# A change to a kernel

A Trainium2 kernel in raw Bass. Each change is traced through the code before it is run; then its result is given, and at the end why.

## The inputs

The reference program's inputs, by name, type and shape:

~~~text
x: float32 [4, 512, 512]
ctx_2048: float32 [4, 64, 512]
mask_BxSxS2_ff0: float32 [4, 512, 64]
g_xattn: float32 [2]
g_ffn: float32 [2]
L0_xattn_wq: float32 [512, 2048]
L0_xattn_wk: float32 [512, 512]
L0_xattn_wv: float32 [512, 512]
L0_xattn_wo: float32 [2048, 512]
L0_xattn_wk_ctx: float32 [512, 512]
L0_xattn_wv_ctx: float32 [512, 512]
L0_xattn_q_norm_w: float32 [128]
L0_xattn_k_norm_w: float32 [128]
L0_ffn_gate_w: float32 [16, 512]
L0_ffn_w_gate: float32 [16, 512, 352]
L0_ffn_w_up: float32 [16, 512, 352]
L0_ffn_w_down: float32 [16, 352, 512]
L0_ffn_sw_gate: float32 [512, 704]
L0_ffn_sw_up: float32 [512, 704]
L0_ffn_sw_down: float32 [704, 512]
L1_xattn_wq: float32 [512, 512]
L1_xattn_bq: float32 [512]
L1_xattn_wk: float32 [512, 512]
L1_xattn_bk: float32 [512]
L1_xattn_wv: float32 [512, 512]
L1_xattn_bv: float32 [512]
L1_xattn_wo: float32 [512, 512]
L1_xattn_bo: float32 [512]
L1_ffn_w1: float32 [2048, 512]
L1_ffn_g1: float32 [512]
L1_ffn_w2: float32 [2048, 512]
L1_ffn_g2: float32 [512]
L1_ffn_w3: float32 [512, 2048]
L1_ffn_g3: float32 [2048]
~~~

## The kernel

This version passes the check below. Parts that the changes do not touch are left out, as marked.

~~~python
from contextlib import ExitStack
import numpy as np
import concourse.bass as bass
from concourse import mybir
F32 = mybir.dt.float32
F32R = mybir.dt.float32r
BF16 = mybir.dt.bfloat16
F16 = mybir.dt.float16
I32 = mybir.dt.int32
ALU = mybir.AluOpType
ACT = mybir.ActivationFunctionType
AX = mybir.AxisListType
P = 128
B = 4
L = 512
D = 512
KD = D // P
NT = B * L // P
BT = L // P
T = 64
HD = 128
KVH = 4
GH = 4
KEYS = T + L
E = 16
TOPK = 4
I = 352
IS = 704
CAP = 256
EXPERT_TILES = -(-I // P)
H1 = 16
D1 = D // H1
F1 = 2048
# ... lines 34 to 36 left out
BIG = 1536.0
ROUND = 12582912.0 + 0x6600
def low_half(ap):
    return ap.bitcast(F16).rearrange("p (n two) -> p n two", two=2)[:, :, 0]
class Chain:
    def __init__(self, eng, sem):
        self.eng, self.sem, self.before, self.count = eng, sem, 0, 0
    def base(self, before):
        self.before, self.count = before, 0
    def link(self, ins):
        self.count += 1
        ins.then_inc(self.sem, 1)
    def order(self):
        self.eng.wait_ge(self.sem, self.before + self.count)
class Scope:
    def __init__(self, nc, ctx, stage):
        self.nc, self.ctx, self.stage, self.sems = nc, ctx, stage, []
        ctx.callback(self.clear)
    def clear(self):
        self.nc.clear_and_free_semaphores(self.sems)
        self.nc.all_engine_barrier()
    def sb(self, name, shape, dt=F32):
        return self.ctx.enter_context(self.nc.sbuf_tensor(f"{self.stage}_{name}", shape, dt))
    def ps(self, name, shape, dt=F32):
        return self.ctx.enter_context(self.nc.psum_tensor(f"{self.stage}_{name}", shape, dt))
    def sem(self, name):
        self.sems.append(self.nc.alloc_semaphore(f"{self.stage}_{name}"))
        return self.sems[-1]
# ... lines 65 to 70 left out
def attention0_stage(nc, x, ident, tri, gates, xT, x_in, ctx_in, wq_in, wk_in, wv_in, wo_in, wkc_in, wvc_in, qw_in, kw_in, g_xattn, g_ffn,
# ... lines 72 to 95 left out
    NH = GH + 1
# ... lines 97 to 159 left out
    def keys(t):
        return T + P * (t % BT + 1)
    def par(t):
        return t // BT % 2
    with ExitStack() as ctx:
        s_ = Scope(nc, ctx, "a0")
        raw = s_.sb("raw", [P, KD, 512])
        whi = s_.sb("whi", [P, 2, KD, 512], F32R)
        wlo = s_.sb("wlo", [P, 2, KD, 512], F32R)
# ... lines 169 to 171 left out
        sw = {n: s_.sb(f"sin_{n}", [P, BT, 2, HD // 2]) for n in "qk"}
# ... lines 173 to 185 left out
        sq = s_.sb("sq", [P, NH, HD])
# ... lines 187 to 192 left out
        ssc, msc, src = (s_.sb(n, [P, 2, KVH]) for n in ("ssc", "msc", "src"))
# ... lines 194 to 201 left out
        ctx_raw = qa[:].rearrange("p u h d -> p (u h d)")[:, 0:2 * D].rearrange("p (t d) -> p t d", t=2)
        wkv = pw[:].rearrange("p u n -> p (u n)").rearrange("p (k a n) -> p k a n", k=KD, a=2)
        even, odd = (pr[u][:].rearrange("p h n -> p (h n)") for u in range(2))
        ctxT = [home.rearrange("p (k n) -> p k n", k=KD) for home in (even[:, 0:D], tern[:].rearrange("p u n -> p (u n)").bitcast(F32))]
# ... lines 206 to 213 left out
        TR = s_.ps("TR", [P, 2, 512])
        A = s_.ps("A", [P, 2, 512])
        ctx_loaded, tab_loaded, raw_loaded = s_.sem("ctx_loaded"), s_.sem("tab_loaded"), s_.sem("raw_loaded")
# ... lines 217 to 221 left out
        x_loaded = [s_.sem(f"x_loaded{b}") for b in range(B)]
# ... lines 223 to 241 left out
        SPLIT = KEYS // 2
# ... lines 243 to 628 left out
                        sem, count = {"P": (pT_ready, turn(before[2])), "T": (qT_ready, tile), "K": (kT_ready, tile),
                                      "Z": (ctx_copied, tile), "R": (xT_ready, tile), "H": (ck_copied, tile)}[before[0]]
# ... lines 631 to 745 left out
def ffn0_front_stage(nc, x, ident, tri, gates, gate_in, consts, sg_in, su_in, sd_in, ex_raw, ex_loaded, ex_weights,
                     xn_dram, y_dram, ids, slot_weight, xg, gathered):
    IT = [P] * 5 + [IS - 5 * P]
    AT = [sum(IT[:j]) for j in range(len(IT))]
    NI = len(IT)
    R0 = IT[0]
    NE = NT * E
    RING = 4
    NS = CAP // P
# ... lines 755 to 757 left out
    with ExitStack() as ctx:
        s = Scope(nc, ctx, "m")
        gh, gl, uh, ul = (ctx.enter_context(nc.sbuf_tensor(f"m_{q}", [P, KD, IS], F32R, side="right"))
                          for q in ("gh", "gl", "uh", "ul"))
        dh, dl = (s.sb(q, [R0, NI, D], F32R) for q in ("dh", "dl"))
        with ExitStack() as early:
            landing = early.enter_context(nc.sbuf_tensor("m_landing", [P, 2, NI * L], F32))
        midh, midl = (s.sb(q, [P, NI, L], F32R) for q in ("midh", "midl"))
        raw = [landing[:, z, 0:KD * IS].rearrange("p (k n) -> p k n", k=KD) for z in range(2)]
# ... lines 767 to 769 left out
        sil, mid = (s.sb(q, [P, 2, L]) for q in ("sil", "mid"))
# ... lines 771 to 780 left out
        lg, pm, mask, rank, valid, part, pos, eq, tmp, wgt = (s.sb(q, [P, NT, E]) for q in (
            "lg", "pm", "mask", "rank", "valid", "part", "pos", "eq", "tmp", "wgt"))
        half = lg
# ... lines 784 to 789 left out
        ones = s.sb("ones", [P, NE])
        red, inv = s.sb("red", [P, NT]), s.sb("inv", [P, NT])
# ... lines 792 to 800 left out
        DN = s.ps("DN", [P, 2, 512])
        LG = s.ps("LG", [P, 512])
        R = s.ps("R", [P, 512])
        w_loaded = [[s.sem(f"w_loaded{j}{k}") for k in range(KD)] for j in range(2)]
# ... lines 805 to 810 left out
        turned, copied, gw_turned, gw_ready, lg_ready = (s.sem(q) for q in ("turned", "copied", "gw_turned", "gw_ready", "lg_ready"))
        x_hi, x_lo, gu_full, silu_done, mid_done, mid_hi, mid_lo, dn_full, x_done = (s.sem(q) for q in (
            "x_hi", "x_lo", "gu_full", "silu_done", "mid_done", "mid_hi", "mid_lo", "dn_full", "x_done"))
# ... lines 814 to 854 left out
            def _(pool):
                pool.wait_ge(half_ready, 1)
                for i in range(NT):
                    pool.wait_ge(var_ready, i + 1)
                    pool.tensor_tensor(rstd[:, i % 2], veps[:, i % 2], mhalf[:], ALU.pow).then_inc(rstd_ready, 1)
                for r in range(RING):
                    pool.wait_ge(stored[r], 16 * NT // RING)
                pool.wait_ge(ids_ready, 1)
                for e in range(2):
                    for t in range(NS):
                        pool.indirect_dma_start(out=xg[:, e, t], out_offset=None, in_=xn_dram,
                                                in_offset=bass.IndirectOffsetOnAxis(ap=ids[:, NS * e + t:NS * e + t + 1], axis=0)).then_inc(gathered[e], 16)
# ... lines 867 to 1000 left out
                def step(ins):
                    c.link(ins)
                    c.order()
# ... lines 1004 to 1190 left out
    return (side[:, 0:gu].rearrange("p (k n) -> p k n", k=KD), side[:, gu:2 * gu].rearrange("p (k n) -> p k n", k=KD),
            side[:, 2 * gu:2 * gu + EXPERT_TILES * D].rearrange("p (k n) -> p k n", k=EXPERT_TILES))
def load_expert(sp, raw, loaded, e, wg_in, wu_in, wd_in):
    g, up, d = expert_parts(raw)
    for dst, src in ((g, wg_in), (up, wu_in)):
        sp.dma_start(dst, src[bass.ds(e, 1)].rearrange("o (k p) n -> p (o k) n", p=P)).then_inc(loaded, 16)
    wd = wd_in[bass.ds(e, 1)].rearrange("o i n -> (o i) n")
# ... lines 1198 to 1204 stand in the diff
    GU = KD * I
    FULL = 2 * GU + (NI - 1) * D
    TAIL = IT[-1][1]
# ... lines 1208 to 1225 stand in the diff
        dn_full, dn_copied = s.sem("dn_full"), s.sem("dn_copied")
        def pieces(j):
            if j < 2:
                return [(slice(0, P), slice(j * GU, (j + 1) * GU))]
            return [(slice(0, P), slice(2 * GU, FULL)), (slice(0, TAIL), slice(FULL, FULL + D))]
        with nc.Block() as block:
            @block.sync
            def _(sp):
                for e in range(2, E):
                    sp.wait_ge(gu_lo, 2 * (e - 1))
# ... lines 1236 to 1241 stand in the diff
                    return bass.IndirectOffsetOnAxis(ap=ids[:, NS * e + t:NS * e + t + 1], axis=0)
                def gather(e):
                    pool.wait_ge(x_turned, e - 1)
                    for t in range(NS):
                        pool.indirect_dma_start(out=xg[:, e % 2, t], out_offset=None, in_=xn_dram,
                                                in_offset=slots(e, t)).then_inc(gathered[e % 2], 16)
# ... lines 1248 to 1253 left out
                def add(e):
                    if e > 0:
                        pool.wait_ge(added, 16 * NS * e)
                    for t in range(NS):
                        pool.wait_ge(dn_copied, NS * e + t + 1)
                        pool.indirect_dma_start(out=y_dram, out_offset=slots(e, t), in_=eo[:, e % 2, t], in_offset=None,
                                                compute_op=ALU.add).then_inc(added, 16)
                split_lo(0)
                for e in range(E):
                    if e + 2 < E:
                        gather(e + 2)
                    if e + 1 < E:
# ... lines 1266 to 1271 stand in the diff
                def turn(e):
                    pe.wait_ge(gathered[e % 2], 16 * NS * (e // 2 + 1))
                    if e >= 1:
                        pe.wait_ge(x_lo, e)
                    for t in range(NS):
# ... lines 1277 to 1282 stand in the diff
                    gh, uh, dh = expert_parts(whi[u])
                    gl, ul, dl = expert_parts(wlo[u])
                    pe.wait_ge(x_lo, e + 1)
                    for t, (i0, rows) in enumerate(IT):
                        n = NI * e + t
                        if n >= 2:
                            pe.wait_ge(mid_done, n - 1)
                        for side, (wh, wl) in enumerate(((gh, gl), (uh, ul))):
                            if t == 0:
                                pe.wait_ge(gu_lo, 2 * e + side + 1)
                            for k in range(KD):
# ... lines 1294 to 1299 stand in the diff
                    for t in range(NS):
                        if e >= 1:
                            pe.wait_ge(dn_copied, NS * (e - 1) + t + 1)
                        for k, (i0, rows) in enumerate(IT):
                            if t == 0:
                                pe.wait_ge(mid_lo, NI * e + k + 1)
                            tok = slice(t * P, (t + 1) * P)
# ... lines 1307 to 1314 stand in the diff
                        if e >= 2:
                            act.wait_ge(dn_full, NS * (e - 1))
                    for q, cs in pieces(j):
                        last = act.activation(whi[e % 2][q, cs], raw[q, e % 2, cs], ACT.Copy)
                    last.then_inc(whi_ready, 1)
                def split_x(e):
# ... lines 1321 to 1333 left out
                for e in range(E):
                    for t, (i0, rows) in enumerate(IT):
                        n = NI * e + t
                        act.wait_ge(gu_full, n + 1)
                        if n >= 2:
                            act.wait_ge(mid_done, n - 1)
                        act.activation(sil[0:rows, n % 2], GUP[0:rows, n % 2, 0], ACT.Silu).then_inc(silu_done, 1)
                        act.wait_ge(mid_done, n + 1)
                        if t == 0 and e >= 2:
                            act.wait_ge(dn_full, NS * (e - 1))
# ... lines 1344 to 1352 stand in the diff
                    ve.wait_ge(x_hi, e + 1)
                    for t in range(NS):
                        tok = slice(t * P, (t + 1) * P)
                        last = ve.tensor_tensor(xgl[:, e % 2, :, tok], TR[:, t].rearrange("p (k t) -> p k t", k=KD),
                                                xgh[:, e % 2, :, tok].bitcast(F32), ALU.subtract)
                    last.then_inc(x_lo, 1)
                def split_down(e):
                    ve.wait_ge(whi_ready, NW * e + NW)
# ... lines 1361 to 1368 stand in the diff
                        ve.wait_ge(silu_done, n + 1)
                        ve.tensor_tensor(mid[0:rows, n % 2], GUP[0:rows, n % 2, 1], sil[0:rows, n % 2], ALU.mult).then_inc(mid_done, 1)
# ... lines 1371 to 1538 stand in the diff
    DVE_ORDER = "b0 D0 o0 M0 x0 Y0 N0 m0"
    POOL_ORDER = "B0 s0 p0 A0"
    AHEAD = {"PE": {"T": 2, "Q": 1, "K": 1, "S": 0, "P": -1, "V": -1, "U": -2, "Y": -2},
             "ACT": {"c": 3, "v": 3, "q": 2, "i": 1, "k": 1, "e": 0, "t": -1, "O": -1},
             "DVE": {"b": 3, "m": 3, "x": 2, "D": 0, "M": 0, "N": -1, "o": -2, "Y": -2},
             "POOL": {"B": 2, "p": 3, "s": 0, "A": -2}}
# ... lines 1545 to 1552 left out
    with ExitStack() as ctx:
        s_ = Scope(nc, ctx, "a1")
        ident_h = s_.sb("ident_h", [P, P], F16)
        half, mhalf, big = s_.sb("half", [P, 1]), s_.sb("mhalf", [P, 1]), s_.sb("big", [P, 1])
# ... lines 1557 to 1568 left out
        inv = s_.sb("inv", [P, H1 // 2, 2])
# ... lines 1570 to 1582 left out
        const_ready, dve = s_.sem("const_ready"), s_.sem("dve")
# ... lines 1584 to 1589 left out
        biased, x_done, turned = s_.sem("biased"), s_.sem("x_done"), s_.sem("turned")
        with nc.Block() as block:
            @block.sync
            def _(sp):
                prefetch(sp, turned)
            @block.gpsimd
            def _(pool):
                pool.wait_ge(const_ready, 6)
                def do(name, n, s):
                    u = s % 2
                    if name == "B":
                        pool.wait_ge(cx_ready, s + 1)
                        pool.tensor_tensor(x[:, s], x[:, s], gbo[:], ALU.add).then_inc(biased, 1)
                    if name == "p":
                        pool.wait_ge(var_ready, s + 1)
                        if s > 1:
                            pool.wait_ge(m_ready, 2 * (s - 1))
                        pool.tensor_tensor(root[:, u], var[:, u], half[:], ALU.pow).then_inc(root_ready, 1)
                        pool.tensor_tensor(unroot[:, u], var[:, u], mhalf[:], ALU.pow).then_inc(root_ready, 1)
                    if name == "s":
                        pool.wait_ge(max_ready, s + 1)
                        pool.tensor_tensor(p[:, u], p[:, u], pm[:, u].unsqueeze(2).broadcast_to([P, H1, T]), ALU.subtract).then_inc(centred, 1)
                    if name == "A":
                        pool.wait_ge(y_ready, s + 1)
                        pool.wait_ge(biased, s + 1)
                        pool.tensor_tensor(x[:, s], x[:, s], y[:, u], ALU.add).then_inc(x_done, 1)
                walk("POOL", POOL_ORDER, do)
# ... lines 1617 to 1665 left out
                def link(ins):
                    c.link(ins)
                    c.order()
# ... lines 1669 to 1825 left out
        ident_h = s_.sb("ident_h", [P, P], F16)
        big = s_.sb("big", [P, 1])
        half, mhalf, vbias, sbias = s_.sb("half", [P, 1]), s_.sb("mhalf", [P, 1]), s_.sb("vbias", [P, 1]), s_.sb("sbias", [P, 1])
# ... lines 1829 to 1850 left out
        const_ready, dve = s_.sem("const_ready"), s_.sem("dve")
# ... lines 1852 to 1872 left out
            def _(sp):
                out_rows = out.rearrange("b t d -> (b t) d")
                for s in range(NT):
                    sp.wait_ge(x_done, s + 1)
                    sp.dma_start(out_rows[s * P:(s + 1) * P, :], x[:, s]).then_inc(stored, 16)
                sp.wait_ge(stored, 16 * NT)
            @block.gpsimd
            def _(pool):
                pool.wait_ge(const_ready, 10)
                def do(name, n, s):
                    u = s % 2
                    if name == "h":
                        pool.wait_ge(h_ready, NC * s + n + 1)
                        if s > 1:
                            pool.wait_ge(hq_ready, 2 * (s - 2) + n // 2 + 1)
                        pool.tensor_tensor(hg[:, u, part(n)], h[:, u, part(n)], g3[:, part(n)], ALU.mult).then_inc(hg_ready, 1)
                    if name == "y":
                        pool.wait_ge(cx_ready, s + 1)
                        if s > 1:
                            pool.wait_ge(xq_ready, 2 * (s - 2) + n + 1)
                        pool.tensor_tensor(y[:, u, n], cx[:, u], g12[:, n], ALU.mult).then_inc(y_ready, 1)
                    if name == "t":
                        pool.wait_ge(ss_ready, s + 1)
                        pool.tensor_tensor(rooth[:, u], ssum[:, u], half[:], ALU.pow).then_inc(rooth_ready, 1)
                        pool.tensor_tensor(unrooth[:, u], ssum[:, u], mhalf[:], ALU.pow).then_inc(rooth_ready, 1)
                    if name == "p":
                        pool.wait_ge(var_ready, s + 1)
                        pool.tensor_tensor(root[:, u], var4[:, u], half[:], ALU.pow).then_inc(root_ready, 1)
                        pool.tensor_tensor(unroot[:, u], var4[:, u], mhalf[:], ALU.pow).then_inc(root_ready, 1)
                walk(POOL_ORDER, do)
# ... lines 1903 to 1949 left out
                def link(ins):
                    c.link(ins)
                    c.order()
# ... lines 1953 to 1980 left out
                        ve.tensor_scalar(xqT[:, u].rearrange("p k t -> p (k t)"), TB[:, TB_USE["T", s, 0] % 2], BIG, None,
                                         ALU.subtract).then_inc(xq_copied, 1)
# ... lines 1983 to 2048 left out
def build(nc, a, consts, out):
    with ExitStack() as ctx:
        def sb(scope, name, shape, dt=F32):
            return scope.enter_context(nc.sbuf_tensor(name, shape, dt))
        x = sb(ctx, "x_res", [P, NT, D])
        ident = sb(ctx, "ident_f32", [P, P])
        tri = sb(ctx, "tri_f32", [P, P])
        gates = sb(ctx, "gates", [P, 4])
        mean, at = sb(ctx, "mean", [P, 3]), sb(ctx, "at", [P, 3])
        tern_dram = [nc.dram_tensor(f"tern{j}", shape, BF16).ap() for j, shape in enumerate(((F1, D), (F1, D), (D, F1)))]
# ... lines 2059 to 2067 left out
        xn_dram = nc.dram_tensor("xn_rows", (NT * P + CAP, D), F32).ap()
        y_dram = nc.dram_tensor("y_rows", (NT * P + CAP, D), F32).ap()
        bridge, kept = ctx.enter_context(ExitStack()), ctx.enter_context(ExitStack())
        added = ctx.enter_context(nc.semaphore("expert_added"))
        att_loaded = [ctx.enter_context(nc.semaphore(f"att_loaded{j}")) for j in range(6)]
        x_loaded = [ctx.enter_context(nc.semaphore(f"x_loaded{b}")) for b in range(B)]
        with ExitStack() as layer:
            RAW, OUT = [P, 2, 2 * KD * I + EXPERT_TILES * D], [P, 2, CAP // P, D]
            with nc.sbuf_tensor("expert_out", OUT, F32, side="right") as eo, nc.sbuf_tensor("expert_raw", RAW, F32, side="right") as raw:
                pass
            ids = sb(kept, "ids", [P, E * CAP // P], I32)
            slot_weight = sb(kept, "slot_weight", [P, E * CAP // P])
            xg = sb(kept, "xg", [P, 2, CAP // P, D])
            shared = Scope(nc, layer, "ex")
            loaded = [shared.sem(f"loaded{u}") for u in range(2)]
            gathered = [shared.sem(f"gathered{u}") for u in range(2)]
            weights = (a["L0_ffn_w_gate"], a["L0_ffn_w_up"], a["L0_ffn_w_down"])
            ffn0_front_stage(nc, x, ident, tri, gates, a["L0_ffn_gate_w"], consts, a["L0_ffn_sw_gate"], a["L0_ffn_sw_up"],
                             a["L0_ffn_sw_down"], raw, loaded, weights, xn_dram, y_dram, ids, slot_weight, xg, gathered)
            ctx_raw, bv, gbo = sb(kept, "ctx_raw", [P, 2, D]), sb(kept, "bv", [P, D]), sb(kept, "gbo", [P, D])
            bq, bk = sb(kept, "bq", [P, KD]), sb(kept, "bk", [P, KD])
            def load_attention1(sp):
                sp.dma_start(ctx_raw[:], a["ctx_2048"].rearrange("b t d -> (b t) d").rearrange("(t p) d -> p t d", p=P)).then_inc(att_loaded[4], 16)
                for j, w in enumerate(("wk", "wv", "wq", "wo")):
                    sp.dma_start(x[:, j * KD:(j + 1) * KD], a[f"L1_xattn_{w}"].rearrange("(o p) c -> p o c", p=P)).then_inc(att_loaded[j], 16)
                with nc.allow_non_contiguous_dma(reason="one bias column per partition"):
                    sp.dma_start(bk[:], a["L1_xattn_bk"].rearrange("(o p) -> p o", p=P)).then_inc(att_loaded[5], 16)
# ... lines 2095 to 2126 stand in the diff
    inv = (1.0 / np.float32(10000.0) ** (np.arange(0, HD, 2, dtype=np.float32) / np.float32(HD))).astype(np.float32)
    ang = np.outer(np.arange(L, dtype=np.float32), inv).astype(np.float32)
    ang = np.concatenate([ang, ang], -1)
    sign = np.where(np.arange(HD) < HD // 2, -1.0, 1.0).astype(np.float32)
    q = np.arange(P)
    NS = CAP // P
    parts = np.zeros((P, NT, 5))
# ... lines 2134 to 2165 left out
~~~

## The check

Each version is built for the chip and then run in the instruction-level simulator with its race detector on. The run must end, and the outputs must be finite and agree with the reference within bounds. A version can fail by a data race, a semaphore race, a deadlock, NaN or inf, wrong values, a read of memory that it has not written, or a refusal by the build. The simulator fills memory that was never written with NaN and refuses most reads of bytes that still belong to an earlier tile. The race detector takes semaphore waits and drains, with what follows from them, as order. Queue order serves between TensorE's matmuls and transposes, except in the row-tile case below; on another engine it does not order a compute instruction's write after an earlier compute instruction's read, whatever the distance. It also counts as data races, when nothing orders them, two engines on one PSUM bank and 32-partition quadrant, reads included; two matmuls from different row tiles of one tiling mode into one bank and quadrant; and two Pool instructions in which different Q7 cores both read or both write the same 16 partitions, the cores being counted from each operand's start partition. A wait on an engine's compute instruction covers its earlier compute instructions. Most reads of SBUF or PSUM bytes last written under another tensor's name are refused, padding included.

## Change 1, to the kernel above

~~~diff
--- before.py
+++ after.py
@@ -1198,7 +1198,8 @@
     full = (EXPERT_TILES - 1) * P
     sp.dma_start(d[:, 0:EXPERT_TILES - 1], wd[0:full].rearrange("(k p) n -> p k n", p=P)).then_inc(loaded, 16)
     sp.dma_start(d[0:I - full, EXPERT_TILES - 1], wd[full:I]).then_inc(loaded, 16)
-def experts_stage(nc, ident, xn_dram, y_dram, wg_in, wu_in, wd_in, raw, loaded, ids, slot_weight, xg, gathered, eo, added, load_next):
+def experts_stage(nc, ident, xn_dram, y_dram, wg_in, wu_in, wd_in, raw, loaded, ids, slot_weight, xg, gathered, eo, added, load_next,
+                  homes, attention, x, mean, at, gates, mask_in, att_loaded, x_loaded):
     IT = [(0, 128), (128, 128), (256, 96)]
     NI = len(IT)
     NS = CAP // P
@@ -1208,18 +1209,31 @@
     NW = 3
     with ExitStack() as ctx:
         s = Scope(nc, ctx, "e")
-        whi = [s.sb(f"whi{u}", [P, 2 * GU + NI * D], F32R) for u in range(2)]
-        wlo = [s.sb(f"wlo{u}", [P, 2 * GU + NI * D], F32R) for u in range(2)]
-        xgh = s.sb("xgh", [P, 2, KD, CAP], F32R)
-        xgl = s.sb("xgl", [P, 2, KD, CAP], F32R)
-        sil = s.sb("sil", [P, 2, CAP])
-        midh = s.sb("midh", [P, 2, NI, CAP], F32R)
-        midl = s.sb("midl", [P, 2, NI, CAP], F32R)
-        TR = s.ps("TR", [P, NS, 512])
-        GUP = s.ps("GUP", [P, 2, 2, CAP])
-        DN = s.ps("DN", [P, NS, 512])
-        MID = s.ps("MID", [P, 2, 512])
+        whi, wlo, xgh, xgl, sil, midh, midl = homes["sbuf"]
+        TR, GUP, MID, DN = homes["psum"]
         mid = MID[:, :, 0:CAP]
+        wT, sq, gsw, mask, kbd, vbd, ctx_raw, bk, bv, bq, gbo, amax, sw, inv, ident_h, scalars = attention
+        att_turns = s.ps("att_turns", [P, 2, 512])
+        M = s.ps("M", [P, 2, 512])
+        TRB = s.ps("TRB", [P, 2, 1024], F16)
+        w_raw = x[:].rearrange("p (j o) d -> p j o d", j=4)
+        kvT = raw[:, 0, 0:2 * KD * D].rearrange("p (w k n) -> p w k n", w=2, k=KD)
+        ones, nbig = raw[:, 0, 2 * KD * D:2 * KD * D + P], raw[:, 0, 2 * KD * D + P:2 * KD * D + P + 1]
+        wi = raw[:, 1, 0:2 * KD * D].rearrange("p (w o n) -> p w o n", w=2, o=KD)
+        ctxT = xg[:, 0].rearrange("p t d -> p (t d)").rearrange("p (k n) -> p k n", k=KD)
+        vs = xg[:, 1]
+        diag = ctx_raw[:, 0].rearrange("p (o n) -> p o n", o=KD)
+        one_m, ratio, lu, um, lnu = (scalars[:, j] for j in range(5))
+        SCALE = float(np.float32(1.0 / np.sqrt(D1)))
+        TURNS = [(ctx_raw[:, t], ctxT[:, :, t * P:(t + 1) * P]) for t in range(2)]
+        TURNS += [(w_raw[:, w, o], kvT[:, w, :, o * P:(o + 1) * P]) for w in range(2) for o in range(KD)]
+        ACT_TURNS, DVE_TURNS = (0, 1, 2, 3, 6, 8), (4, 5, 7, 9)
+        *w_loaded, ctx_loaded, bias_loaded = att_loaded
+        const_ready, ones_ready, quant_ready, diag_ready = s.sem("const_ready"), s.sem("ones_ready"), s.sem("quant_ready"), s.sem("diag_ready")
+        tr_full, tr_act, tr_dve, trb_full, trb_act, trb_dve = (s.sem(q) for q in (
+            "tr_full", "tr_act", "tr_dve", "trb_full", "trb_act", "trb_dve"))
+        m_full, m_act, m_dve, mask_loaded, lu_ready, ln_ready, dve = (s.sem(q) for q in (
+            "m_full", "m_act", "m_dve", "mask_loaded", "lu_ready", "ln_ready", "dve"))
         whi_ready, gu_lo, down_lo = s.sem("whi_ready"), s.sem("gu_lo"), s.sem("down_lo")
         x_turned, x_hi, x_lo = s.sem("x_turned"), s.sem("x_hi"), s.sem("x_lo")
         gu_full, silu_done, mid_done, mid_hi, mid_lo = (s.sem(q) for q in ("gu_full", "silu_done", "mid_done", "mid_hi", "mid_lo"))
@@ -1236,6 +1250,15 @@
                     sp.wait_ge(down_lo, e - 1)
                     load_expert(sp, raw[:, e % 2], loaded[e % 2], e, wg_in, wu_in, wd_in)
                 load_next(sp)
+                sp.wait_ge(dn_full, NS * E)
+                sp.dma_start(mask[:], mask_in.rearrange("b t k -> (b t) k").rearrange("(s p) k -> p s k", p=P)).then_inc(mask_loaded, 16)
+                sp.wait_ge(tr_full, len(TURNS))
+                sp.wait_ge(quant_ready, 2 * KD)
+                sp.wait_ge(added, 16 * NS * E)
+                for b in range(B):
+                    sp.dma_start(x[:, b * BT:(b + 1) * BT, :],
+                                 y_dram[b * L:(b + 1) * L].rearrange("(t p) d -> p t d", p=P)).then_inc(x_loaded[b], 16)
+                sp.wait_ge(mask_loaded, 16)
             @block.gpsimd
             def _(pool):
                 def slots(e, t):
@@ -1266,6 +1289,12 @@
                         split_lo(e + 1)
                     if e >= 1:
                         add(e - 1)
+                pool.wait_ge(dn_full, NS * (E - 1))
+                pool.memset(kbd[:].rearrange("p g b n -> p (g b n)"), 0.0).then_inc(const_ready, 1)
+                pool.memset(vbd[:].rearrange("p b j n -> p (b j n)"), 0.0).then_inc(const_ready, 1)
+                pool.wait_ge(const_ready, 2)
+                for side in range(2):
+                    pool.memset(vbd[side * T:(side + 1) * T, :, :, 2 * D1 + side], 1.0).then_inc(const_ready, 1)
                 add(E - 1)
             @block.tensor
             def _(pe):
@@ -1277,6 +1306,47 @@
                         for k in range(KD):
                             last = pe.transpose(TR[:, t, k * P:(k + 1) * P], xg[:, e % 2, t, k * P:(k + 1) * P], ident[:])
                     last.then_inc(x_turned, 1)
+                def wait_copy(n):
+                    if n in ACT_TURNS:
+                        pe.wait_ge(tr_act, ACT_TURNS.index(n) + 1)
+                    else:
+                        pe.wait_ge(tr_dve, DVE_TURNS.index(n) + 1)
+                def att_turn(n):
+                    if n == 0:
+                        pe.wait_ge(ctx_loaded, 16)
+                    if n in (2, 2 + KD):
+                        pe.wait_ge(w_loaded[n // (2 + KD)], 16)
+                    if n >= 2:
+                        wait_copy(n - 2)
+                    for k in range(KD):
+                        last = pe.transpose(att_turns[:, n % 2, k * P:(k + 1) * P], TURNS[n][0][:, k * P:(k + 1) * P], ident[:])
+                    last.then_inc(tr_full, 1)
+                def keys(o):
+                    if o == 0:
+                        for n in (3, 5):
+                            wait_copy(n)
+                        pe.wait_ge(mid_done, NI * E)
+                    if o >= 2:
+                        pe.wait_ge((m_dve, m_act)[o % 2], 1)
+                    for k in range(KD):
+                        last = pe.matmul(M[:, o % 2, 0:B * T], kvT[:, 0, k, o * P:(o + 1) * P], ctxT[:, k], start=k == 0, stop=k == KD - 1)
+                    last.then_inc(m_full, 1)
+                def values(t):
+                    if t == 0:
+                        for n in (8, 9):
+                            wait_copy(n)
+                    pe.wait_ge((m_dve, m_act)[t], 2)
+                    for k in range(KD):
+                        last = pe.matmul(M[:, t], ctxT[:, k, t * P:(t + 1) * P], kvT[:, 1, k], start=k == 0, stop=k == KD - 1)
+                    last.then_inc(m_full, 1)
+                def quant_turn(n):
+                    w, o = n // KD, n % KD
+                    pe.wait_ge(quant_ready, n + 1)
+                    if n >= 2:
+                        pe.wait_ge((trb_act, trb_dve)[n % 2], n // 2)
+                    for k in range(KD):
+                        last = pe.transpose(TRB[:, n % 2, k * P:(k + 1) * P], low_half(wi[:, w, o, k * P:(k + 1) * P]), ident_h[:])
+                    last.then_inc(trb_full, 1)
                 turn(0)
                 for e in range(E):
                     u = e % 2
@@ -1294,6 +1364,9 @@
                                 last = mm3(pe, GUP[0:rows, n % 2, side], wh[:, k, i0:i0 + rows], wl[:, k, i0:i0 + rows],
                                            xgh[:, u, k], xgl[:, u, k], k == 0, k == KD - 1)
                         last.then_inc(gu_full, 1)
+                        if e == E - 1:
+                            att_turn(2 * t)
+                            att_turn(2 * t + 1)
                     if e + 1 < E:
                         turn(e + 1)
                     pe.wait_ge(down_lo, e + 1)
@@ -1307,8 +1380,45 @@
                             last = mm3(pe, DN[:, t], midh[0:rows, u, k, tok], midl[0:rows, u, k, tok], dh[0:rows, k], dl[0:rows, k],
                                        k == 0, k == NI - 1)
                         last.then_inc(dn_full, 1)
+                att_turn(6)
+                att_turn(7)
+                keys(0)
+                keys(1)
+                att_turn(8)
+                att_turn(9)
+                keys(2)
+                keys(3)
+                for n in range(KD):
+                    quant_turn(n)
+                values(0)
+                values(1)
+                pe.wait_ge(diag_ready, 1)
+                pe.wait_ge(ones_ready, 1)
+                pe.wait_ge(m_dve, 3)
+                for o in range(KD):
+                    last = pe.matmul(M[:, 0, o * P:(o + 1) * P], ones, diag[:, o], start=True, stop=True)
+                last.then_inc(m_full, 1)
+                for n in range(KD, 2 * KD):
+                    quant_turn(n)
             @block.scalar
             def _(act):
+                def copy_turn(n):
+                    act.wait_ge(tr_full, n + 1)
+                    act.activation(TURNS[n][1], att_turns[:, n % 2].rearrange("p (k t) -> p k t", k=KD), ACT.Copy).then_inc(tr_act, 1)
+                def keys(o):
+                    act.wait_ge(m_full, o + 1)
+                    if o == 1:
+                        act.wait_ge(const_ready, 4)
+                        act.wait_ge(bias_loaded, 64)
+                    for h in range(4):
+                        q = slice(D1 * h, D1 * (h + 1))
+                        last = act.activation(kbd[q, o, :, h * T:(h + 1) * T], M[q, 1, 0:B * T].rearrange("p (b t) -> p b t", b=B),
+                                              ACT.Identity, bias=bk[q, o:o + 1])
+                    last.then_inc(m_act, 1)
+                def copy_weight(n):
+                    act.wait_ge(trb_full, n + 1)
+                    act.activation(wT[n // KD][:, :, n % KD * P:(n % KD + 1) * P], TRB[:, n % 2, 0:D].rearrange("p (k t) -> p k t", k=KD),
+                                   ACT.Identity, bias=nbig).then_inc(trb_act, 1)
                 def split_hi(e, j):
                     if j == 0:
                         act.wait_ge(loaded[e % 2], 64 * (e // 2 + 1))
@@ -1344,9 +1454,21 @@
                         act.activation(midh[0:rows, e % 2, t], mid[0:rows, n % 2], ACT.Copy).then_inc(mid_hi, 1)
                         if e + 1 < E:
                             split_hi(e + 1, t)
+                        elif t < 2:
+                            copy_turn(2 * t)
+                            copy_turn(2 * t + 1)
                     if e + 1 < E:
                         split_x(e + 1)
                     scale(e)
+                copy_turn(6)
+                keys(1)
+                copy_turn(8)
+                keys(3)
+                act.wait_ge(ones_ready, 2)
+                for n in range(0, 2 * KD, 2):
+                    copy_weight(n)
+                act.wait_ge(lu_ready, 1)
+                act.activation(lnu, lu, ACT.Ln).then_inc(ln_ready, 1)
             @block.vector
             def _(ve):
                 def split_x(e):
@@ -1361,8 +1483,45 @@
                     for q, cs in pieces(2):
                         last = ve.tensor_tensor(wlo[e % 2][q, cs], raw[q, e % 2, cs], whi[e % 2][q, cs].bitcast(F32), ALU.subtract)
                     last.then_inc(down_lo, 1)
+                c = Chain(ve, dve)
+                def step(ins):
+                    c.link(ins)
+                    c.order()
+                def copy_turn(n):
+                    ve.wait_ge(tr_full, n + 1)
+                    ve.tensor_copy(TURNS[n][1], att_turns[:, n % 2].rearrange("p (k t) -> p k t", k=KD)).then_inc(tr_dve, 1)
+                def sizes(w):
+                    ve.wait_ge(w_loaded[2 + w], 16)
+                    for o in range(KD):
+                        c.link(ve.tensor_reduce(amax[:, w, o:o + 1], w_raw[:, 2 + w, o], AX.X, ALU.max, apply_absolute_value=True))
+                def quantise(w):
+                    for o in range(KD):
+                        ve.tensor_scalar(wi[:, w, o], w_raw[:, 2 + w, o], inv[:, w, o:o + 1], ROUND, ALU.mult, ALU.add).then_inc(quant_ready, 1)
+                def keys(o):
+                    ve.wait_ge(m_full, o + 1)
+                    if o == 0:
+                        ve.wait_ge(const_ready, 4)
+                        ve.wait_ge(bias_loaded, 64)
+                    for h in range(4):
+                        q = slice(D1 * h, D1 * (h + 1))
+                        last = ve.tensor_scalar(kbd[q, o, :, h * T:(h + 1) * T], M[q, 0, 0:B * T].rearrange("p (b t) -> p b t", b=B),
+                                                bk[q, o:o + 1], None, ALU.add)
+                    last.then_inc(m_dve, 1)
+                def values(t):
+                    ve.wait_ge(m_full, KD + t + 1)
+                    ve.tensor_tensor(vs[:, t], M[:, t], bv[:], ALU.add).then_inc(m_dve, 1)
+                    ve.wait_ge(m_dve, 3 + t)
+                    for half in range(2):
+                        src = vs[half * T:(half + 1) * T, t].rearrange("p (j s d) -> p j s d", s=2, d=D1)
+                        for side in range(2):
+                            c.link(ve.tensor_copy(vbd[side * T:(side + 1) * T, 2 * t + half, :, side * D1:(side + 1) * D1], src[:, :, side]))
+                def copy_weight(n):
+                    ve.wait_ge(trb_full, n + 1)
+                    ve.tensor_scalar(wT[n // KD][:, :, n % KD * P:(n % KD + 1) * P], TRB[:, n % 2, 0:D].rearrange("p (k t) -> p k t", k=KD),
+                                     BIG, None, ALU.subtract).then_inc(trb_dve, 1)
                 split_x(0)
                 split_down(0)
+                c.link(ve.tensor_copy(ident_h[:], ident[:]))
                 for e in range(E):
                     for t, (i0, rows) in enumerate(IT):
                         n = NI * e + t
@@ -1371,168 +1530,50 @@
                         ve.wait_ge(mid_hi, n + 1)
                         ve.tensor_tensor(midl[0:rows, e % 2, t], mid[0:rows, n % 2], midh[0:rows, e % 2, t].bitcast(F32),
                                          ALU.subtract).then_inc(mid_lo, 1)
+                        if (e, t) == (E - 1, 0):
+                            sizes(0)
                     if e + 1 < E:
                         split_x(e + 1)
                         split_down(e + 1)
-def attention1_setup_stage(nc, ident, gates, ctx_raw, raw, bk, bv, bq, gbo, mask_in, wT, sq, gsw, mask, kbd, vbd, x, y_dram, added,
-                           att_loaded, x_loaded, mean, at):
-    SCALE = float(np.float32(1.0 / np.sqrt(D1)))
-    with ExitStack() as ctx:
-        s = Scope(nc, ctx, "b")
-        ctxT = s.sb("ctxT", [P, KD, B * T])
-        kvT = s.sb("kvT", [P, 2, KD, D])
-        amax = s.sb("amax", [P, 2, KD])
-        sw = s.sb("sw", [P, 2, KD])
-        inv = s.sb("inv", [P, 2, KD])
-        wi = raw[:, 2:4]
-        diag = s.sb("diag", [P, KD, P])
-        ones = s.sb("ones", [P, P])
-        nbig = s.sb("nbig", [P, 1])
-        ident_h = s.sb("ident_h", [P, P], F16)
-        vs = s.sb("vs", [P, 2, D])
-        TR = s.ps("TR", [P, 2, 512])
-        TRB = s.ps("TRB", [P, 2, 1024], F16)
-        M = s.ps("M", [P, 2, 512])
-        one_m, ratio, u, um, lnu = (s.sb(n, [P, 3]) for n in ("one_m", "ratio", "u", "um", "lnu"))
-        u_ready, ln_ready = s.sem("u_ready"), s.sem("ln_ready")
-        *loaded, ctx_loaded, bias_loaded = att_loaded
-        dve, const_ready, quant_ready, diag_ready = s.sem("dve"), s.sem("const_ready"), s.sem("quant_ready"), s.sem("diag_ready")
-        tr_full, tr_copied, trb_full, trb_copied = s.sem("tr_full"), s.sem("tr_copied"), s.sem("trb_full"), s.sem("trb_copied")
-        m_full, m_read = s.sem("m_full"), s.sem("m_read")
-        mask_loaded = s.sem("mask_loaded")
-        TURNS = [(ctx_raw[:, t], ctxT[:, :, t * P:(t + 1) * P]) for t in range(2)]
-        TURNS += [(raw[:, w, o], kvT[:, w, :, o * P:(o + 1) * P]) for w in range(2) for o in range(KD)]
-        with nc.Block() as block:
-            @block.sync
-            def _(sp):
-                sp.dma_start(mask[:], mask_in.rearrange("b t k -> (b t) k").rearrange("(s p) k -> p s k", p=P)).then_inc(mask_loaded, 16)
-                sp.wait_ge(added, 16 * E * CAP // P)
-                for b in range(B):
-                    if b == 0:
-                        sp.wait_ge(tr_full, len(TURNS))
-                    if b == 2:
-                        sp.wait_ge(trb_full, 2 * KD)
-                    sp.dma_start(x[:, b * BT:(b + 1) * BT, :],
-                                 y_dram[b * L:(b + 1) * L].rearrange("(t p) d -> p t d", p=P)).then_inc(x_loaded[b], 16)
-                sp.wait_ge(mask_loaded, 16)
-            @block.tensor
-            def _(pe):
-                pe.wait_ge(ctx_loaded, 16)
-                for r, (src, _) in enumerate(TURNS):
-                    if r in (2, 2 + KD):
-                        pe.wait_ge(loaded[r // (2 + KD)], 16)
-                    if r >= 2:
-                        pe.wait_ge(tr_copied, r - 1)
-                    for k in range(KD):
-                        last = pe.transpose(TR[:, r % 2, k * P:(k + 1) * P], src[:, k * P:(k + 1) * P], ident[:])
-                    last.then_inc(tr_full, 1)
-                pe.wait_ge(tr_copied, len(TURNS))
-                use = 0
-                for o in range(KD):
-                    if use >= 2:
-                        pe.wait_ge(m_read, use - 1)
-                    for k in range(KD):
-                        last = pe.matmul(M[:, use % 2, 0:B * T], kvT[:, 0, k, o * P:(o + 1) * P], ctxT[:, k], start=k == 0, stop=k == KD - 1)
-                    last.then_inc(m_full, 1)
-                    use += 1
-                for t in range(2):
-                    pe.wait_ge(m_read, use - 1)
-                    for k in range(KD):
-                        last = pe.matmul(M[:, use % 2], ctxT[:, k, t * P:(t + 1) * P], kvT[:, 1, k], start=k == 0, stop=k == KD - 1)
-                    last.then_inc(m_full, 1)
-                    use += 1
-                pe.wait_ge(diag_ready, 1)
-                pe.wait_ge(m_read, use - 1)
-                for o in range(KD):
-                    last = pe.matmul(M[:, use % 2, o * P:(o + 1) * P], ones[:], diag[:, o], start=True, stop=True)
-                last.then_inc(m_full, 1)
-                for w in range(2):
-                    for o in range(KD):
-                        r = w * KD + o
-                        pe.wait_ge(quant_ready, r + 1)
-                        if r >= 2:
-                            pe.wait_ge(trb_copied, r - 1)
-                        for k in range(KD):
-                            last = pe.transpose(TRB[:, r % 2, k * P:(k + 1) * P], low_half(wi[:, w, o, k * P:(k + 1) * P]), ident_h[:])
-                        last.then_inc(trb_full, 1)
-            @block.scalar
-            def _(act):
-                for r, (_, dst) in enumerate(TURNS):
-                    act.wait_ge(tr_full, r + 1)
-                    act.activation(dst, TR[:, r % 2].rearrange("p (k t) -> p k t", k=KD), ACT.Copy).then_inc(tr_copied, 1)
-                for r in range(2 * KD):
-                    w, o = r // KD, r % KD
-                    act.wait_ge(trb_full, r + 1)
-                    act.activation(wT[w][:, :, o * P:(o + 1) * P], TRB[:, r % 2, 0:D].rearrange("p (k t) -> p k t", k=KD),
-                                   ACT.Identity, bias=nbig[:]).then_inc(trb_copied, 1)
-                act.wait_ge(u_ready, 1)
-                act.activation(lnu[:], u[:], ACT.Ln).then_inc(ln_ready, 1)
-            @block.gpsimd
-            def _(pool):
-                pool.memset(kbd[:].rearrange("p g b n -> p (g b n)"), 0.0).then_inc(const_ready, 1)
-                pool.memset(vbd[:].rearrange("p b j n -> p (b j n)"), 0.0).then_inc(const_ready, 1)
-                pool.wait_ge(const_ready, 2)
-                for side in range(2):
-                    r = slice(side * T, (side + 1) * T)
-                    pool.memset(vbd[r, :, :, 2 * D1 + side], 1.0).then_inc(const_ready, 1)
-            @block.vector
-            def _(ve):
-                c = Chain(ve, dve)
-                def step(ins):
-                    c.link(ins)
-                    c.order()
-                c.link(ve.memset(ones[:], 1.0))
-                c.link(ve.memset(nbig[:], -BIG))
-                c.link(ve.tensor_copy(ident_h[:], ident[:]))
-                for w in range(2):
-                    ve.wait_ge(loaded[2 + w], 16)
-                    for o in range(KD):
-                        c.link(ve.tensor_reduce(amax[:, w, o:o + 1], raw[:, 2 + w, o], AX.X, ALU.max, apply_absolute_value=True))
+                copy_turn(4)
+                copy_turn(5)
+                sizes(1)
                 c.order()
                 step(ve.tensor_scalar(sw[:], amax[:], 1.0 / 127.0, 1e-8, ALU.mult, ALU.max))
                 step(ve.reciprocal(inv[:], sw[:]))
+                copy_turn(7)
+                ve.wait_ge(gu_lo, 2 * E)
+                quantise(0)
+                keys(0)
+                copy_turn(9)
+                quantise(1)
+                keys(2)
+                copy_weight(1)
+                copy_weight(3)
+                ve.memset(ones, 1.0).then_inc(ones_ready, 1)
+                ve.memset(nbig, -BIG).then_inc(ones_ready, 1)
                 for o in range(KD):
                     last = ve.tensor_scalar(diag[:, o], ident[:], sw[:, 1, o:o + 1], None, ALU.mult)
                 last.then_inc(diag_ready, 1)
-                ve.wait_ge(const_ready, 4)
-                ve.wait_ge(bias_loaded, 64)
                 c.link(ve.tensor_scalar(sq[:], sw[:, 0], SCALE, None, ALU.mult))
                 c.link(ve.tensor_scalar(bq[:], bq[:], SCALE, None, ALU.mult))
                 c.link(ve.tensor_scalar(gbo[:], gbo[:], gates[:, 2:3], None, ALU.mult))
-                use = 0
-                for o in range(KD):
-                    ve.wait_ge(m_full, use + 1)
-                    for h in range(4):
-                        r = slice(D1 * h, D1 * (h + 1))
-                        last = ve.tensor_scalar(kbd[r, o, :, h * T:(h + 1) * T], M[r, use % 2, 0:B * T].rearrange("p (b t) -> p b t", b=B),
-                                                bk[r, o:o + 1], None, ALU.add)
-                    last.then_inc(m_read, 1)
-                    use += 1
-                for t in range(2):
-                    ve.wait_ge(m_full, use + 1)
-                    ve.tensor_tensor(vs[:, t], M[:, use % 2], bv[:], ALU.add).then_inc(m_read, 1)
-                    use += 1
-                    ve.wait_ge(m_read, use)
-                    for half in range(2):
-                        src = vs[half * T:(half + 1) * T, t].rearrange("p (j s d) -> p j s d", s=2, d=D1)
-                        for side in range(2):
-                            c.link(ve.tensor_copy(vbd[side * T:(side + 1) * T, 2 * t + half, :, side * D1:(side + 1) * D1], src[:, :, side]))
-                ve.wait_ge(m_full, use + 1)
-                ve.tensor_scalar(gsw[:], M[:, use % 2], gates[:, 2:3], None, ALU.mult).then_inc(m_read, 1)
-                for w in range(2):
-                    for o in range(KD):
-                        ve.tensor_scalar(wi[:, w, o], raw[:, 2 + w, o], inv[:, w, o:o + 1], ROUND, ALU.mult, ALU.add).then_inc(quant_ready, 1)
-                        ve.wait_ge(quant_ready, w * KD + o + 1)
-                step(ve.tensor_scalar(one_m[:], mean[:], -1.0, 1.0, ALU.mult, ALU.add))
-                step(ve.reciprocal(ratio[:], one_m[:]))
-                step(ve.scalar_tensor_tensor(ratio[:], ratio[:], 2.0, mean[:], ALU.mult, ALU.mult))
-                ve.tensor_scalar(u[:], ratio[:], 1.0, 1.0 + 2.0 ** -23, ALU.add, ALU.max).then_inc(u_ready, 1)
-                ve.wait_ge(u_ready, 1)
-                step(ve.tensor_scalar(um[:], u[:], 1.0, None, ALU.subtract))
-                step(ve.reciprocal(um[:], um[:]))
-                step(ve.scalar_tensor_tensor(um[:], ratio[:], 0.5 / 127.0, um[:], ALU.mult, ALU.mult))
+                step(ve.tensor_scalar(one_m, mean[:], -1.0, 1.0, ALU.mult, ALU.add))
+                step(ve.reciprocal(ratio, one_m))
+                step(ve.scalar_tensor_tensor(ratio, ratio, 2.0, mean[:], ALU.mult, ALU.mult))
+                ve.tensor_scalar(lu, ratio, 1.0, 1.0 + 2.0 ** -23, ALU.add, ALU.max).then_inc(lu_ready, 1)
+                ve.wait_ge(lu_ready, 1)
+                step(ve.tensor_scalar(um, lu, 1.0, None, ALU.subtract))
+                step(ve.reciprocal(um, um))
+                step(ve.scalar_tensor_tensor(um, ratio, 0.5 / 127.0, um, ALU.mult, ALU.mult))
+                values(0)
+                values(1)
+                ve.wait_ge(m_full, KD + 3)
+                c.link(ve.tensor_scalar(gsw[:], M[:, 0], gates[:, 2:3], None, ALU.mult))
+                copy_weight(5)
+                copy_weight(7)
                 ve.wait_ge(ln_ready, 1)
-                step(ve.tensor_tensor(at[:], lnu[:], um[:], ALU.mult))
+                step(ve.tensor_tensor(at[:], lnu, um, ALU.mult))
 def attention1_stage(nc, x, x_loaded, ident, wT, sq, bq, gsw, gbo, mask, kbd, vbd, prefetch):
     PE_ORDER = "S0 U0 P0 Q0 P1 T0 Y0 V0 K0 V1"
     ACT_ORDER = "q0 t0 i0 t1 c0 v0 k0 e0 O0"
@@ -2095,32 +2136,42 @@
                     sp.dma_start(bq[:], a["L1_xattn_bq"].rearrange("(o p) -> p o", p=P)).then_inc(att_loaded[5], 16)
                 sp.dma_start(bv[:], a["L1_xattn_bv"].partition_broadcast(P)).then_inc(att_loaded[5], 16)
                 sp.dma_start(gbo[:], a["L1_xattn_bo"].partition_broadcast(P)).then_inc(att_loaded[5], 16)
+            amax, sw, inv = (sb(kept, q, [P, 2, KD]) for q in ("w_amax", "w_scale", "w_inv"))
+            ident_h, scalars = sb(kept, "w_ident_h", [P, P], F16), sb(kept, "w_scalars", [P, 5, 3])
             bridge.enter_context(nc.sbuf_tensor("expert_out_kept", OUT, F32, side="right"))
-            layer.enter_context(nc.sbuf_tensor("expert_raw_kept", RAW, F32, side="right"))
-            experts_stage(nc, ident, xn_dram, y_dram, *weights, raw, loaded, ids, slot_weight, xg, gathered, eo, added, load_attention1)
+            bridge.enter_context(nc.sbuf_tensor("expert_raw_kept", RAW, F32, side="right"))
+            with ExitStack() as experts:
+                HALVES, TURNED, MIDDLE = [P, 2 * KD * I + EXPERT_TILES * D], [P, 2, KD, CAP], [P, 2, EXPERT_TILES, CAP]
+                pairs = [[sb(experts, f"e_w{half}{u}", HALVES, F32R) for half in ("hi", "lo")] for u in range(2)]
+                xgh, xgl = (sb(experts, f"e_xg{half}", TURNED, F32R) for half in "hl")
+                sil = sb(experts, "e_sil", [P, 2, CAP])
+                midh, midl = (sb(experts, f"e_mid{half}", MIDDLE, F32R) for half in "hl")
+                psum = [experts.enter_context(nc.psum_tensor(f"e_{q}", shape, F32)) for q, shape in (
+                    ("TR", [P, CAP // P, 512]), ("GUP", [P, 2, 2, CAP]), ("MID", [P, 2, 512]), ("DN", [P, CAP // P, 512]))]
+                homes = {"sbuf": ([p[0] for p in pairs], [p[1] for p in pairs], xgh, xgl, sil, midh, midl), "psum": psum}
+            att = kept.enter_context(ExitStack())
+            wT = [sb(att, f"wT{w}", [P, KD, D], BF16) for w in range(2)]
+            kbd = sb(att, "kbd", [P, KD, B, 4 * T])
+            vbd = sb(att, "vbd", [P, B, H1 // 2, 2 * D1 + 2])
+            sq, gsw = sb(att, "sq", [P, KD]), sb(att, "gsw", [P, D])
+            mask = sb(att, "mask", [P, NT, T])
+            attention = (wT, sq, gsw, mask, kbd, vbd, ctx_raw, bk, bv, bq, gbo, amax, sw, inv, ident_h, scalars)
+            experts_stage(nc, ident, xn_dram, y_dram, *weights, raw, loaded, ids, slot_weight, xg, gathered, eo, added, load_attention1,
+                          homes, attention, x, mean, at, gates, a["mask_BxSxS2_ff0"], att_loaded, x_loaded)
         with ExitStack() as weights:
-            with ExitStack() as att:
-                wT = [sb(att, f"wT{w}", [P, KD, D], BF16) for w in range(2)]
-                sq, gsw = sb(att, "sq", [P, KD]), sb(att, "gsw", [P, D])
-                mask = sb(att, "mask", [P, NT, T])
-                kbd = sb(att, "kbd", [P, KD, B, 4 * T])
-                vbd = sb(att, "vbd", [P, B, H1 // 2, 2 * D1 + 2])
-                raw = x[:].rearrange("p (j o) d -> p j o d", j=4)
-                attention1_setup_stage(nc, ident, gates, ctx_raw, raw, bk, bv, bq, gbo, a["mask_BxSxS2_ff0"], wT, sq, gsw, mask, kbd, vbd,
-                                       x, y_dram, added, att_loaded, x_loaded, mean, at)
-                bridge.close()
-                w12T = [weights.enter_context(nc.sbuf_tensor(f"w12T{j}", [P, KD, F1], BF16, side="right")) for j in range(2)]
-                w3T = weights.enter_context(nc.sbuf_tensor("w3T", [P, F1 // P, D], BF16, side="right"))
-                g12 = weights.enter_context(nc.sbuf_tensor("g12", [P, 2, D], F32, side="right"))
-                g3 = weights.enter_context(nc.sbuf_tensor("g3", [P, F1], F32, side="right"))
-                def turn_weights(sp, turned):
-                    for w, d in zip((*w12T, w3T), tern_dram):
-                        sp.dma_start_transpose(w[:], d).then_inc(turned, 16)
-                    sp.dma_start(g12[:, 0], a["L1_ffn_g1"].partition_broadcast(P)).then_inc(turned, 16)
-                    sp.dma_start(g12[:, 1], a["L1_ffn_g2"].partition_broadcast(P)).then_inc(turned, 16)
-                    sp.dma_start(g3[:], a["L1_ffn_g3"].partition_broadcast(P)).then_inc(turned, 16)
-                    sp.wait_ge(turned, 96)
-                attention1_stage(nc, x, x_loaded, ident, wT, sq, bq, gsw, gbo, mask, kbd, vbd, turn_weights)
+            bridge.close()
+            w12T = [weights.enter_context(nc.sbuf_tensor(f"w12T{j}", [P, KD, F1], BF16, side="right")) for j in range(2)]
+            w3T = weights.enter_context(nc.sbuf_tensor("w3T", [P, F1 // P, D], BF16, side="right"))
+            g12 = weights.enter_context(nc.sbuf_tensor("g12", [P, 2, D], F32, side="right"))
+            g3 = weights.enter_context(nc.sbuf_tensor("g3", [P, F1], F32, side="right"))
+            def turn_weights(sp, turned):
+                for w, d in zip((*w12T, w3T), tern_dram):
+                    sp.dma_start_transpose(w[:], d).then_inc(turned, 16)
+                sp.dma_start(g12[:, 0], a["L1_ffn_g1"].partition_broadcast(P)).then_inc(turned, 16)
+                sp.dma_start(g12[:, 1], a["L1_ffn_g2"].partition_broadcast(P)).then_inc(turned, 16)
+                sp.dma_start(g3[:], a["L1_ffn_g3"].partition_broadcast(P)).then_inc(turned, 16)
+                sp.wait_ge(turned, 96)
+            attention1_stage(nc, x, x_loaded, ident, wT, sq, bq, gsw, gbo, mask, kbd, vbd, turn_weights)
             kept.close()
             ffn1_stage(nc, x, ident, gates, g12, g3, w12T, w3T, at, out)
 def host_constants():
~~~

### Trace

1. The diff in order.
- `experts_stage` signature: takes `homes`, `attention`, `x`, the mask input and the load semaphores.
- Buffers: the experts' SBUF and PSUM come from `homes`. New PSUM tensors are `att_turns`, `M`, `TRB`. Views are `kvT`, `ones`, `nbig` in `raw[:, 0]`, `wi` in `raw[:, 1]`, `ctxT` and `vs` in `xg`, and `diag` in `ctx_raw`.
- Semaphores: `tr_full/act/dve`, `trb_full/act/dve`, `m_full/act/dve`, `const_ready`, `ones_ready`, `quant_ready`, `diag_ready`, `mask_loaded`, `lu_ready`, `ln_ready`, `dve`.
- SP: mask load and `x` reload appended.
- Pool: four memsets between `add(14)` and `add(15)`.
- PE: `att_turn`, `keys`, `values`, `quant_turn` added.
- ACT: `copy_turn`, `keys`, even `copy_weight(n)`, `Ln`.
- DVE: `sizes`, `copy_turn`, `quantise`, `keys`, odd `copy_weight(n)`, constants, scalars, `values`.
- Old setup stage removed. `build` allocates the homes, frees them, then allocates `wT`, `kbd`, `vbd`, `sq`, `gsw`, `mask`.

2. SBUF overlap. Each half is 2*1408+3*512 = 4352 words, 17408 bytes. Taking the freed space in allocation order, whi0 is 0 to 17408, wlo0 up to 34816, whi1 up to 52224. The attention set is 8192 (`wT`) + 16384 (`kbd`) + 8448 (`vbd`) + 16 + 2048 + 4096 = 39184 bytes, so `kbd` and `vbd` lie in whi0 and wlo0, while the end of `gsw` and `mask` lie in whi1. Does the Pool memset hit live weights? It waits `dn_full, NS * (E - 1)` = 30, so expert 14, the last user of half 0, has finished its down matmuls. The mask DMA waits `dn_full` 32, after expert 15's. Both close.

3. PSUM. The homes take 2+2+2+2 = 8 banks. After release, in order, `att_turns` covers TR, `M` covers GUP, `TRB` covers MID. TR: PE at e=15 waited `x_lo` 16, and DVE waited `x_hi` before that, so both readers are done. GUP: `keys(0)` waits `mid_done` 48, which follows the Silu reads. MID: the down matmuls waited `mid_lo` 48, after `mid_hi`. No conflict there.

4. `kvT` over `raw[:, 0]`. Expert 14 used it last. ACT's `copy_turn(2)` follows `tr_full` 3, which PE issues after waiting `gu_lo` for expert 15 and `down_lo` 15; Pool and DVE have left that half. `ctxT` over `xg[:, 0]` follows `tr_full` 1, after PE's `turn(14)`.

5. `wi` over `raw[:, 1]`. `quantise(0)` waits `gu_lo` 32. The DVE's own read of words 2816 to 4352 in `split_down(15)` is closed through `copy_turn(7)`: `tr_full` 8 comes from PE after its `down_lo` 16 wait.

6. Transposes. PE issues turns 0 to 5 within e=15, then 6, 7, keys 0, 1, turns 8, 9, keys 2, 3. Turn 2 waits copy 0 (`tr_act` 1), which ACT does at t=0. Turn 4 waits copy 2 (`tr_act` 3), done at t=1. Turn 6 waits copy 4 (`tr_dve` 1), turn 7 copy 5 (2), turn 8 copy 6 (`tr_act` 5), turn 9 copy 7 (`tr_dve` 3). DVE reaches copy 7 after `sizes(1)`, whose loads SP issues unconditionally in `load_next`. These advance.

7. Key products. PE `keys(2)` waits `m_dve` 1, `keys(3)` waits `m_act` 1. ACT `keys(1)` waits `m_full` 2 and `const_ready` 4. Pool gives four increments after `dn_full` 30, before it needs expert 15's `dn_copied`. DVE `keys(0)` then `copy_turn(9)`, `quantise(1)`, `keys(2)`. PE turn 9 needed only copy 7. ACT then does `copy_turn(8)` and `keys(3)`. All reach `m_full` 4, `m_act` 2, `m_dve` 2, `quant_ready` 8.

8. Weight transposes on PE: `for n in range(KD): quant_turn(n)`.
- n=0: `quant_ready` 1 met; `trb_full` becomes 1.
- n=1: `trb_full` becomes 2.
- n=2: `pe.wait_ge((trb_act, trb_dve)[n % 2], n // 2)`, so `trb_act` >= 1.
- n=3: would wait `trb_dve` >= 1, and would raise `trb_full` to 4.

9. Who gives `trb_act` 1? ACT's `copy_weight(0)`. In ACT's stream the line before that loop is `act.wait_ge(ones_ready, 2)`, present because the bias `nbig` is a DVE memset. So ACT stands there until `ones_ready` is 2.

10. Who gives `ones_ready`? Only `ve.memset(ones, 1.0).then_inc(ones_ready, 1)` and `ve.memset(nbig, -BIG).then_inc(ones_ready, 1)`. In the DVE stream they come after
`keys(2)`, `copy_weight(1)`, `copy_weight(3)`.
`copy_weight(1)` waits `trb_full` 2, which is met, and makes `trb_dve` 1. `copy_weight(3)` waits `trb_full, n + 1` = 4.

11. Question: can `trb_full` reach 4 without ACT? PE is at n=2 with `trb_full` 2, waiting for `trb_act` 1. ACT waits `ones_ready` 2, now 0. DVE waits `trb_full` 4 ahead of both memsets. The Trainium skill's page on PSUM calls the ACT and DVE queues strict FIFO, and its TensorE page says the PE's reorder window only pulls LDWEIGHTS ahead, so MATMULs remain in program order. No instruction can pass its predecessor's wait here. The cycle is PE → ACT → DVE → PE, whatever the timing.

12. Could an omitted line raise one of these? `ones_ready`, `trb_act` and `trb_full` are created in this diff by `s.sem`, so every added use is printed, and they are not passed outside. The removed stage had the `nbig` memset at the head of the DVE stream, ahead of any wait, so the same dependence had no cycle there.

13. Remaining places. `values(0)` waits `m_dve` 2 and `values(1)` waits `m_act` 2; the gate product waits `m_dve` 3; counts 5, 6, 7 of `m_full` match the DVE waits. The SP reload waits `tr_full` 10, `quant_ready` 8 and `added` 512, which covers reads of `x`. `ones` ends at word 4224 and `nbig` is word 4224 of 4352, in bounds. The bridge still releases its right-side tensors in reverse order.

14. Weighing. No earlier race, unwritten read or operand fault emerges from the printed lines. The wait cycle of steps 8 to 11 is certain on every schedule once PE gets to `quant_turn(2)`. The forecast is that the run stops there, with PE, ACT and DVE waiting on each other.

Verdict before the run: it deadlocks (chance of passing: 3 in 100).

### Result

The version deadlocked.

~~~text
DeadlockException: Deadlock detected!
simulate(): machine quiescent with 25 timeline(s) still parked — deadlock:
  core 0 I-16876: parked on SemWait { wait: SyncWait { sync_type: semaphore, id: 123, ant_name: Some("e_trb_act"), wait_mode: sem_ge_imm, wait_value: Some(1), wait_reg: None }, receive_overhead_ns: 29 }
  core 0 I-17442: parked on SemWait { wait: SyncWait { sync_type: semaphore, id: 116, ant_name: Some("e_ones_ready"), wait_mode: sem_ge_imm, wait_value: Some(2), wait_reg: None }, receive_overhead_ns: 4 }
  core 0 I-17790: parked on SemWait { wait: SyncWait { sync_type: semaphore, id: 122, ant_name: Some("e_trb_full"), wait_mode: sem_ge_imm, wait_value: Some(4), wait_reg: None }, receive_overhead_ns: 7 }
[cut]
~~~

## Trying a fix

Step 11 found this fault. PE at `quant_turn(2)` is parked on `e_trb_act` for 1, ACT on `e_ones_ready` for 2 and DVE, in `copy_weight(3)`, on `e_trb_full` for 4. The repair must issue both constant memsets before DVE waits on a transpose that needs ACT.

~~~diff
--- before.py
+++ after.py
@@ -1549,8 +1549,8 @@
                 quantise(1)
                 keys(2)
+                ve.memset(ones, 1.0).then_inc(ones_ready, 1)
+                ve.memset(nbig, -BIG).then_inc(ones_ready, 1)
                 copy_weight(1)
                 copy_weight(3)
-                ve.memset(ones, 1.0).then_inc(ones_ready, 1)
-                ve.memset(nbig, -BIG).then_inc(ones_ready, 1)
                 for o in range(KD):
                     last = ve.tensor_scalar(diag[:, o], ident[:], sw[:, 1, o:o + 1], None, ALU.mult)
~~~

After `keys(2)` the memsets wait for nothing, so `ones_ready` reaches 2, ACT gives `trb_act` 1 and PE can bring `trb_full` to 4. The later turns 4 to 7 find copies 2 to 5 in order. Words 4096 to 4224 of `raw[:, 0]` were last read for expert 14; `down_lo` 15, PE's wait and `tr_full` order those reads first. The remaining risk is a race or value fault that the deadlock hid; none shows in the printed lines. Chance of passing: 85 in 100.

The patched version passed the check.

The run confirms the forecast; the patched version was not run on a chip. The patch cures the fault and gives up nothing of the change. By the code, the memsets could also stand between `copy_weight(1)` and `copy_weight(3)`. "The repair must issue both constant memsets before DVE waits" is too strong: memsets moved to another engine would not stand in DVE's stream at all, though their writes would need their own ordering.

## Why change 1 failed

The deciding rule is from the code, that each engine's stream meets its waits in order, and the Trainium skill's PSUM page supports it with strict FIFO queues for ScalarE and VectorE. Before the change, the `nbig` memset stood ahead of any wait in the DVE stream. A chip would hang too: the skill's debugging page lists unsatisfiable semaphore waits as a cause of hangs.

The trace in hindsight. The forecast was right. Steps 8 to 11 decided it and hold, and step 12 correctly noted where the removed stage had the `nbig` memset. Steps 2 and 3 place the new tensors over the freed ones by assuming that the allocator fills in order, which no printed line shows. The deadlock does not test that. The patched version leaves those placements and the overlays of steps 4 and 5 unchanged, and the check accepted them there. The trace named no second fault, and the run showed none.

To carry over. When one engine waits for a semaphore that another engine's instruction raises, check that no wait ahead of that instruction in its stream needs, directly or through a third engine, work that the waiting engine does only after its own wait. PSUM copies that alternate between two engines, as here, can close such a cycle through the engine that fills the banks.
